# Start-up loads moved to the sync queue, one-time gate preparation deferred on the scalar engine, and phase-one step orders rearranged on the scalar and tensor engines

A Trainium2 kernel in raw Bass, reviewed for correctness before it was run.

## The reference

~~~python
import numpy as np
import jax
import jax.numpy as jnp
def _softmax(x, axis=-1):
    return jax.nn.softmax(x, axis=axis)
def _gelu(x):
    return jax.nn.gelu(x, approximate=True)
def _silu(x):
    return jax.nn.silu(x)
def _sigmoid(x):
    return jax.nn.sigmoid(x)
def _layernorm(x, axis=-1, eps=1e-05):
    m = jnp.mean(x, axis=axis, keepdims=True)
    v = jnp.var(x, axis=axis, keepdims=True)
    return (x - m) / jnp.sqrt(v + eps)
def _scatter_add(tgt, idx, src, axis=0):
    return tgt.at[idx].add(src)
def _segment_sum(src, seg, n):
    return jax.ops.segment_sum(src, seg, n)
kernel_name = 'mk_flamingo_gated_d1_seqx_r8_e623b3'
def setup_inputs(seed: int=0):
    np.random.seed(seed)
    _w = jnp.asarray
    def _rec_inputs():
        import jax
        import jax.numpy as jnp
        _rk = jax.random.key(seed)
        x = 7.22e-05 + 1 * jax.random.normal(jax.random.fold_in(_rk, 1), (64, 128, 128), jnp.float32)
        _lenS = 128 - jax.random.randint(jax.random.fold_in(_rk, 7), (64,), 0, max(1, 128 // 4) + 1, jnp.int32)
        _lenS2 = 120 - jax.random.randint(jax.random.fold_in(_rk, 8), (64,), 0, max(1, 120 // 4) + 1, jnp.int32)
        _ctx_1024P = jax.random.normal(jax.random.fold_in(_rk, 11), (64, 16, 128), jnp.float32)
        _ctx_1024c = jax.random.dirichlet(jax.random.fold_in(_rk, 511), 0.3 * jnp.ones((16,), jnp.float32), (64, 120))
        _ctx_1024t = jnp.einsum('bsk,bkd->bsd', _ctx_1024c, _ctx_1024P)
        _ctx_1024t = _ctx_1024t * jax.lax.rsqrt(jnp.mean(jnp.square(_ctx_1024t)) + 1e-12) * 0.953939
        ctx_1024 = 4.13588e-05 + 0.999923 * (_ctx_1024t + 0.3 * jax.random.normal(jax.random.fold_in(_rk, 611), (64, 120, 128), jnp.float32))
        _g = jax.random.normal(jax.random.fold_in(_rk, 9001), (2, 1), jnp.float32)
        _g = jnp.sign(_g) * jnp.maximum(jnp.abs(_g), 1.0) + (_g == 0) * 1.0
        g_xattn = _g[0]
        g_ffn = _g[1]
        return (x, ctx_1024, g_xattn, g_ffn)
    x, ctx_1024, g_xattn, g_ffn = _rec_inputs()
    def _L0_xattn_setup():
        import jax, jax.numpy as jnp
        import numpy as np
        import math
        B, S, H = (4, 256, 128)
        key = jax.random.key(seed)
        k1, k2, k3, k4 = jax.random.split(key, 4)
        queries = jax.random.normal(k1, (B, S, H), dtype=jnp.float32)
        keys = jax.random.normal(k2, (B, S, H), dtype=jnp.float32)
        values = jax.random.normal(k3, (B, S, H), dtype=jnp.float32)
        W_out = jax.random.normal(k4, (H, H), dtype=jnp.float32) * (1.0 / math.sqrt(H))
        b_out = jnp.zeros((H,), dtype=jnp.float32)
        return {'queries': queries, 'keys': keys, 'values': values, 'W_out': W_out, 'b_out': b_out}
    _L0_xattn_all = _L0_xattn_setup()
    _L0_xattn_in = {k: v for k, v in _L0_xattn_all.items() if k in ('W_out', 'b_out')}
    del _L0_xattn_all
    def _L0_ffn_setup():
        import jax, jax.numpy as jnp
        import numpy as np
        H = 128
        I = 256
        E = 8
        B, S = (2, 512)
        EPS = 1e-05
        INIT = 0.02
        def _layernorm(x, w, b):
            mu = jnp.mean(x, axis=-1, keepdims=True)
            var = jnp.mean(jnp.square(x - mu), axis=-1, keepdims=True)
            return (x - mu) * jax.lax.rsqrt(var + EPS) * w + b
        key = jax.random.key(seed)
        ks = jax.random.split(key, 9)
        return {'hidden_states': jax.random.normal(ks[0], (B, S, H), jnp.float32), 'ln_w': jnp.ones((H,), jnp.float32), 'ln_b': jnp.zeros((H,), jnp.float32), 'router_w': jax.random.normal(ks[1], (H, E), jnp.float32) * INIT, 'gate_w': jax.random.normal(ks[2], (E, H, I), jnp.float32) * INIT, 'up_w': jax.random.normal(ks[3], (E, H, I), jnp.float32) * INIT, 'down_w': jax.random.normal(ks[4], (E, I, H), jnp.float32) * INIT, 'sh_gate': jax.random.normal(ks[5], (H, I), jnp.float32) * INIT, 'sh_up': jax.random.normal(ks[6], (H, I), jnp.float32) * INIT, 'sh_down': jax.random.normal(ks[7], (I, H), jnp.float32) * INIT}
    _L0_ffn_all = _L0_ffn_setup()
    _L0_ffn_in = {k: v for k, v in _L0_ffn_all.items() if k in ('ln_w', 'ln_b', 'router_w', 'gate_w', 'up_w', 'down_w', 'sh_gate', 'sh_up', 'sh_down')}
    del _L0_ffn_all
    return {'x': x, 'ctx_1024': ctx_1024, 'g_xattn': g_xattn, 'g_ffn': g_ffn, 'L0_xattn_W_out': _L0_xattn_in['W_out'], 'L0_xattn_b_out': _L0_xattn_in['b_out'], 'L0_ffn_ln_w': _L0_ffn_in['ln_w'], 'L0_ffn_ln_b': _L0_ffn_in['ln_b'], 'L0_ffn_router_w': _L0_ffn_in['router_w'], 'L0_ffn_gate_w': _L0_ffn_in['gate_w'], 'L0_ffn_up_w': _L0_ffn_in['up_w'], 'L0_ffn_down_w': _L0_ffn_in['down_w'], 'L0_ffn_sh_gate': _L0_ffn_in['sh_gate'], 'L0_ffn_sh_up': _L0_ffn_in['sh_up'], 'L0_ffn_sh_down': _L0_ffn_in['sh_down']}
def reference(x, ctx_1024, g_xattn, g_ffn, L0_xattn_W_out, L0_xattn_b_out, L0_ffn_ln_w, L0_ffn_ln_b, L0_ffn_router_w, L0_ffn_gate_w, L0_ffn_up_w, L0_ffn_down_w, L0_ffn_sh_gate, L0_ffn_sh_up, L0_ffn_sh_down):
    import jax
    import jax.numpy as jnp
    def _L0_xattn_ref(queries, keys, values, W_out, b_out):
        import jax, jax.numpy as jnp
        import numpy as np
        import math
        B, S, H = (4, 256, 128)
        scale = 1.0 / math.sqrt(queries.shape[-1])
        scores = jnp.einsum('bqh,bkh->bqk', queries, keys) * scale
        distr = jax.nn.softmax(scores, axis=-1)
        out = jnp.einsum('bqk,bkh->bqh', distr, values)
        out = jnp.einsum('bqh,oh->bqo', out, W_out) + b_out
        return out
    def _L0_ffn_ref(hidden_states, ln_w, ln_b, router_w, gate_w, up_w, down_w, sh_gate, sh_up, sh_down):
        import jax, jax.numpy as jnp
        import numpy as np
        H = 128
        I = 256
        E = 8
        B, S = (2, 512)
        EPS = 1e-05
        INIT = 0.02
        def _layernorm(x, w, b):
            mu = jnp.mean(x, axis=-1, keepdims=True)
            var = jnp.mean(jnp.square(x - mu), axis=-1, keepdims=True)
            return (x - mu) * jax.lax.rsqrt(var + EPS) * w + b
        b, s, h = hidden_states.shape
        normed = _layernorm(hidden_states, ln_w, ln_b)
        xf = normed.reshape(-1, h)
        logits = xf @ router_w
        top_idx = jnp.argmax(logits, axis=-1)
        top_score = jax.nn.sigmoid(jnp.max(logits, axis=-1))
        def body(acc, ew):
            g, u, d, e = ew
            w = jnp.where(top_idx == e, top_score, 0.0)[:, None]
            xe = xf * w
            hmid = jax.nn.silu(xe @ g) * (xe @ u)
            return (acc + hmid @ d, None)
        routed, _ = jax.lax.scan(body, jnp.zeros_like(xf), (gate_w, up_w, down_w, jnp.arange(E)))
        shared = jax.nn.silu(xf @ sh_gate) * (xf @ sh_up) @ sh_down
        moe_out = (routed + shared).reshape(b, s, h)
        return hidden_states + moe_out
    x = x + jnp.tanh(g_xattn[0]) * _L0_xattn_ref(_layernorm(x, axis=-1), ctx_1024, ctx_1024, L0_xattn_W_out, L0_xattn_b_out)
    x = x + jnp.tanh(g_ffn[0]) * _L0_ffn_ref(_layernorm(x, axis=-1), L0_ffn_ln_w, L0_ffn_ln_b, L0_ffn_router_w, L0_ffn_gate_w, L0_ffn_up_w, L0_ffn_down_w, L0_ffn_sh_gate, L0_ffn_sh_up, L0_ffn_sh_down)
    return x
_drawn_inputs = setup_inputs
def setup_inputs(seed=0):
    import zlib
    import numpy as np
    out = dict(_drawn_inputs(seed))
    spreads = {'L0_xattn_b_out': (0.0, 0.1), 'L0_ffn_ln_w': (1.0, 0.6), 'L0_ffn_ln_b': (0.0, 0.8)}
    factors = {'L0_ffn_router_w': 3.861,
     'L0_ffn_gate_w': 3.584,
     'L0_ffn_up_w': 3.59,
     'L0_ffn_down_w': 3.602}
    for name, (base, spread) in spreads.items():
        noise = np.random.default_rng([zlib.crc32(name.encode()), seed]).standard_normal(out[name].shape)
        drawn = base * np.exp(spread * noise) if base else spread * noise
        out[name] = jnp.asarray(drawn.astype(out[name].dtype))
    for name, factor in factors.items():
        out[name] = (out[name] * factor).astype(out[name].dtype)
    return out
~~~

## The kernel before

This version passed the check below.

Parts that the change does not touch are left out, as marked.

~~~python
from contextlib import ExitStack
import concourse.bass as bass
from concourse import mybir
ALU = mybir.AluOpType
ACT = mybir.ActivationFunctionType
F32 = mybir.dt.float32
BF16 = mybir.dt.bfloat16
F32R = mybir.dt.float32r
I32 = mybir.dt.int32
AX_X = mybir.AxisListType.X
P = 128
EPS = 1e-5
GROUP = 4
RING = 4
def flamingo_kernel(nc, x, ctx_in, g_xattn, g_ffn, w_out, b_out, ln_w, ln_b, router_w,
                    gate_w, up_w, down_w, sh_gate, sh_up, sh_down, out):
    B, S, H = x.shape
    K = ctx_in.shape[1]
    E, _, I = gate_w.shape
    assert S == P and H == P and K < P and B % (GROUP * RING) == 0 and I == 2 * P
    GROUPS = B // GROUP
    PAIRS = GROUPS // 2
    PT = 2 * GROUP
    TOKENS = B * S
    CHUNKS = I // P
    REGION = TOKENS + P
    TILE_PAIRS = (TOKENS // P + E) // 2
    TILES = 2 * TILE_PAIRS
    BODY = 2 * RING
    assert TILE_PAIRS % RING == 0 and E <= 8 and BODY <= 8
    Z_ROOT, LN_ROOT, Z_BIAS, EXP_LG, TOKEN = H, H + 1, H + 2, H + 3, H + 4
    ROW = H + 5
    NO_TOKEN = 1 << 20
    WEIGHTS = 6
    SMALL = 16 * 5
    CONSTS = 10
    scratch = nc.dram_tensor("sorted_rows", [E * REGION + P, ROW], F32).ap()
# ... lines 38 to 40 left out
    with ExitStack() as stack:
        def sb(name, shape, dt=F32):
            return stack.enter_context(nc.sbuf_tensor(name, shape, dt))
        def sem(name):
            return stack.enter_context(nc.semaphore(name))
        banks = [stack.enter_context(nc.psum_tensor(f"bank{i}", [P, 512], F32)) for i in range(8)]
# ... lines 47 to 49 left out
        expert_rev = sb("expert_rev", [P, E])
        gates = sb("gates", [P, 2])
        tanh_g = sb("tanh_g", [P, 2])
        w_out_sb = sb("w_out_sb", [P, H])
        w_out_t = sb("w_out_t", [P, H])
        bias_raw = sb("bias_raw", [P, H])
        lnw = sb("lnw", [P, 1])
        lnb = sb("lnb", [P, 1])
        router = sb("router", [P, E])
        gate_up = sb("gate_up", [P, E + 1, 2 * I])
        gate_up_hi = sb("gate_up_hi", [P, E + 1, 2 * I], F32R)
# ... lines 61 to 81 left out
        probsT = sb("probsT", [P, GROUP * P])
        vals = sb("vals", [P, 2, GROUP * H])
        x1 = sb("x1", [P, 2, GROUP, H])
        z_st = sb("z_st", [P, GROUP, 6])
# ... lines 86 to 139 left out
        s_const0 = sem("s_const0")
        s_small = sem("s_small")
        s_big = sem("s_big")
        s_tanh = sem("s_tanh")
        s_woT = sem("s_woT")
        s_wo = sem("s_wo")
        s_gu_hi, s_gu_lo = sem("s_gu_hi"), sem("s_gu_lo")
        s_down = sem("s_down")
# ... lines 148 to 163 left out
        s_elg, s_token = sem("s_elg"), sem("s_token")
        s_gates = sem("s_gates")
        sent = [sem(f"sent{i}") for i in range(RING)]
        s_tab = sem("s_tab")
# ... lines 168 to 173 left out
        s_zT2_ps, s_xfT2, s_xf_lo = sem("s_zT2_ps"), sem("s_xfT2"), sem("s_xf_lo")
        s_gur, s_gus, s_ar, s_as = sem("s_gur"), sem("s_gus"), sem("s_ar"), sem("s_as")
        s_hr, s_hs, s_hT_ps, s_hT = sem("s_hr"), sem("s_hs"), sem("s_hT_ps"), sem("s_hT")
        s_dn, s_res = sem("s_dn"), sem("s_res")
        stored = [sem(f"stored{i}") for i in range(RING)]
        b_n1T, b_ctxT, b_sc, b_val, b_pT, b_att, b_zT, b_lg = banks
        lg_ps = b_lg[:, 0:PT * E].rearrange("p (t e) -> p t e", e=E)
        rank_ps = b_lg[:, 128:128 + (PT + 1) * E].rearrange("p (t e) -> p t e", e=E)
        b_zT2, b_hT, b_dn = banks[0], banks[1], banks[6]
        b_gur, b_gus = banks[2:4], banks[4:6]
        gus_v = [b[:, :].rearrange("p (m t) -> p m t", m=CHUNKS) for b in b_gus]
        def after(u, c, least):
            return not isinstance(u, int) or RING * u + c >= least
        def run_steps(eng, step, last, first_looped, end_looped):
            for t in range(first_looped):
                step(0, t)
            with eng.Fori(first_looped // RING, end_looped // RING) as u:
                for c in range(RING):
                    step(u, c)
            for t in range(end_looped, last + 1):
                step(0, t)
        def chosen(u, c):
            return c % 2 == 1 and live(u, c - 5, GROUPS)
        def placed_pair(u, c):
            if isinstance(u, int) and c > GROUPS:
                return c - 5 if c % 2 == 1 else None
            return c - 6 if c % 2 == 0 and live(u, c - 6, GROUPS) else None
        def live(u, c, count):
            return not isinstance(u, int) or 0 <= RING * u + c < count
        block = stack.enter_context(nc.Block())
        @block.sync
        def _(sp):
            def load_group(u, c):
                g, slot = RING * u + c, c % RING
                if after(u, c, RING):
                    sp.wait_ge(s_x1, g - RING + 1)
                sp.dma_start(x_sb[:, slot], x_v[:, bass.ds(g * GROUP, GROUP), :]).then_inc(x_in[slot], 16)
                if after(u, c, RING):
                    sp.wait_ge(s_ctxT_ps, g - RING + 1)
                sp.dma_start(ctx_sb[0:K, slot], ctx_v[:, bass.ds(g * GROUP, GROUP), :]).then_inc(c_in[slot], 16)
            sp.dma_start(gates[:, 0:1], g_xattn.rearrange("(a h) -> a h", a=1).to_broadcast([P, 1])).then_inc(s_gates, 16)
            sp.dma_start(gates[:, 1:2], g_ffn.rearrange("(a h) -> a h", a=1).to_broadcast([P, 1])).then_inc(s_gates, 16)
            for c in range(RING):
                load_group(0, c)
            sp.wait_ge(s_const, CONSTS)
            sp.dma_start(scratch[E * REGION:E * REGION + P, :], filling[:, :]).then_inc(s_fill, 16)
            sp.dma_start(down_raw[:, 0:E], down_w.rearrange("e (c p) h -> p e c h", p=P)).then_inc(s_big, 16)
            sp.dma_start(down_raw[:, E], sh_down.rearrange("(c p) h -> p c h", p=P)).then_inc(s_big, 16)
            sp.dma_start(gate_up[:, 0:E, 0:I], gate_w.rearrange("e h i -> h e i")).then_inc(s_big, 16)
            sp.dma_start(gate_up[:, 0:E, I:2 * I], up_w.rearrange("e h i -> h e i")).then_inc(s_big, 16)
            sp.dma_start(gate_up[:, E, 0:I], sh_gate).then_inc(s_big, 16)
            sp.dma_start(gate_up[:, E, I:2 * I], sh_up).then_inc(s_big, 16)
            with sp.Fori(1, GROUPS // RING) as u:
                for c in range(RING):
                    load_group(u, c)
            sp.wait_ge(s_fill_row, 1)
            for e in range(E // 2):
                at = sp.value_load(fill_row[0:1, e:e + 1], min_val=0, max_val=E * REGION)
                sp.dma_start(scratch[bass.ds(at, P), :], filling[:, :]).then_inc(s_fill, 16)
            sp.wait_ge(s_fill, 16 * (E + 1))
            sp.wait_ge(s_table, 1)
            for slot in range(RING):
                sp.wait_ge(sent[slot], 16 * GROUP * (GROUPS // RING))
            def load_pair(u, c):
                n, slot = RING * u + c, c % RING
                if after(u, c, RING):
                    sp.wait_ge(s_base, n - RING + 1)
                    sp.wait_ge(s_zT2_ps, n - RING + 1)
                    sp.wait_ge(s_scalars, n - RING + 1)
                    sp.wait_ge(s_table, 1)
                for i in range(2):
                    at = sp.value_load(tile_row[0:1, bass.ds(2 * n + i, 1)], min_val=0, max_val=E * REGION)
                    sp.dma_start(srow[:, slot, i], scratch[bass.ds(at, P), :]).then_inc(r_in[slot], 16)
            for c in range(RING):
                load_pair(0, c)
            with sp.Fori(1, TILE_PAIRS // RING) as u:
                for c in range(RING):
                    load_pair(u, c)
        @block.gpsimd
        def _(pool):
            pool.memset(ident[:, :], 0.0).then_inc(s_const0, 1)
            pool.memset(before[:, :], 1.0).then_inc(s_const0, 1)
            pool.memset(ones[:, :], 1.0).then_inc(s_const, 1)
# ... lines 257 to 283 left out
            def wait_reg(sem, count):
                if not isinstance(count, int):
                    count = pool.to_reg(count)
                    pool.wait_ge(s_const, CONSTS)
# ... lines 288 to 312 left out
                mine = rows_i[:, GROUP * slot:GROUP * slot + GROUP, TOKEN]
                pool.tensor_scalar(mine, mine, RING * GROUP * P, None, ALU.add).then_inc(s_token, 1)
            def step(u, c):
                if live(u, c - 7, GROUPS):
                    scatter(u, c - 7)
                if live(u, c - 8, GROUPS - RING):
                    next_tokens(u, c - 8)
                if live(u, c, GROUPS):
                    x_norm(u, c)
            run_steps(pool, step, GROUPS + 6, 2 * RING, GROUPS)
            def base_of(u, c):
                n, slot = RING * u + c, c % RING
                wait_reg(s_scalars, n + 1)
                if after(u, c, RING):
                    wait_reg(s_res, n - RING + 1)
                    wait_reg(stored[slot], 32 * (u + c // RING))
                pool.tensor_copy(token[:, slot, :], srow_i[:, slot, :, TOKEN])
                for i in range(2):
                    last = pool.tensor_scalar(base[:, slot, i, :], srow[:, slot, i, 0:H], z_scale[:, slot, i:i + 1],
                                              mean[:, slot, i:i + 1], ALU.mult, ALU.add)
                last.then_inc(s_base, 1)
            def store(u, c):
                n, slot = RING * u + c, c % RING
                wait_reg(s_res, n + 1)
                wait_reg(s_base, n + 1)
                for i in range(2):
                    pool.indirect_dma_start(
                        out=out_rows, out_offset=bass.IndirectOffsetOnAxis(ap=token[:, slot, i:i + 1], axis=0),
                        in_=res[:, slot, i, :], in_offset=None,
                        bounds_check=TOKENS - 1, oob_is_err=False).then_inc(stored[slot], 16)
            def step2(u, c):
                if live(u, c, TILE_PAIRS):
                    base_of(u, c)
                if live(u, c - 2, TILE_PAIRS):
                    store(u, c - 2)
            run_steps(pool, step2, TILE_PAIRS + 1, RING, TILE_PAIRS)
            for slot in range(RING):
                pool.wait_ge(stored[slot], 32 * (TILE_PAIRS // RING))
        @block.scalar
        def _(act):
            act.dma_start(w_out_sb[:, :], w_out).then_inc(s_small, 16)
            act.dma_start(bias_raw[:, :], b_out.rearrange("(a h) -> a h", a=1).to_broadcast([P, H])).then_inc(s_small, 16)
            act.dma_start(lnw[:, :], ln_w.rearrange("(h a) -> h a", a=1)).then_inc(s_small, 16)
            act.dma_start(lnb[:, :], ln_b.rearrange("(h a) -> h a", a=1)).then_inc(s_small, 16)
            act.dma_start(router[:, :], router_w).then_inc(s_small, 16)
            act.wait_ge(s_gates, 16 * 2)
            act.activation(tanh_g[:, :], gates[:, :], ACT.Tanh).then_inc(s_tanh, 1)
            act.preload_act_table_set("natural_log_exp_and_others")
            act.wait_ge(s_tanh, 1)
            act.wait_ge(s_small, SMALL)
            at = slice(K // 32 * 32, K + 1)
            for h in range(2):
                act.activation(vals[at, h, :].rearrange("p (j h) -> p j h", h=H),
                               bias_raw[at, :].rearrange("p (a h) -> p a h", a=1).to_broadcast([K + 1 - K // 32 * 32, GROUP, H]),
                               ACT.Copy, scale=tanh_g[at, 0:1]).then_inc(s_wo, 1)
            act.wait_ge(s_woT, 1)
            act.activation(w_out_t[:, :], b_sc[:, 0:H], ACT.Copy, scale=tanh_g[:, 0:1]).then_inc(s_wo, 1)
            def copy_n1(u, c):
                g = RING * u + c
                act.wait_ge(s_n1T_ps, g + 1)
                if after(u, c, 1):
                    act.wait_ge(s_sc, g)
                act.activation(n1T[:, :], b_n1T[:, :], ACT.Copy).then_inc(s_n1T, 1)
            def copy_context(u, c):
                g = RING * u + c
                act.wait_ge(s_ctxT_ps, g + 1)
                if after(u, c, 1):
                    act.wait_ge(s_val_ps, g)
                act.activation(ctxT[:, :], b_ctxT[:, 0:GROUP * K], ACT.Copy).then_inc(s_ctxT, 1)
            def affine(u, c):
                g = RING * u + c
                act.wait_ge(s_zT_ps, g + 1)
                if after(u, c, 1):
                    act.wait_ge(s_lg, g)
                act.activation(xfT[:, :], b_zT[:, :], ACT.Identity, bias=lnb[:, :], scale=lnw[:, :]).then_inc(s_xfT, 1)
            def copy_probs(u, c):
                g = RING * u + c
                act.wait_ge(s_pT_ps, g + 1)
                if after(u, c, 1):
                    act.wait_ge(s_att, g)
                act.activation(probsT[0:K + 1, :], b_pT[0:K + 1, :], ACT.Copy).then_inc(s_pT, 1)
            def copy_values(u, c):
                g = RING * u + c
                act.wait_ge(s_val_ps, g + 1)
                act.wait_ge(s_wo, 3)
                if after(u, c, 2):
                    act.wait_ge(s_att, g - 1)
                act.activation(vals[0:K, c % 2], b_val[0:K, :], ACT.Copy).then_inc(s_val, 1)
            def softmax_exp(u, c):
                g = RING * u + c
                act.wait_ge(s_max, g + 1)
                if after(u, c, 2):
                    act.wait_ge(s_pT_ps, g - 1)
                    act.wait_ge(s_inv, g - 1)
                for j in range(GROUP):
                    last = act.activation(probs[:, c % 2, j, 0:K], b_sc[:, j * K:(j + 1) * K], ACT.Exp,
                                          bias=neg_max[:, c % 2, j:j + 1],
                                          accum_out=probs[:, c % 2, j, K:K + 1])
                last.then_inc(s_prob, 1)
            def score_exp(u, c):
                p = 2 * u + c // 2
                half = PT * ((c // 2) % 2)
                act.wait_ge(s_lmax, p + 1)
                act.activation(rows[:, half:half + PT, EXP_LG], lg_max[:, :], ACT.Exp, scale=-1.0).then_inc(s_elg, 1)
            def first_roots(u, c, lo, hi):
                act.wait_ge(s_xsq if hi == 1 else s_zsq, RING * u + c + 1 if hi == 1 else RING * u + c - 2)
                act.activation(ln_sq[:, lo:hi, :], sq[:, c % 2, lo:hi, :], ACT.Ln).then_inc(s_lnsq, 1)
                act.wait_ge(s_lnsq, RING * u + c + 1)
                act.activation(root0[:, lo:hi, :], ln_sq[:, lo:hi, :], ACT.Exp, scale=-0.5).then_inc(s_root0, 1)
            def z_norm(u, c):
                g, slot, h = RING * u + c, c % RING, (c + 1) % 2
                act.wait_ge(s_zb, g + 1)
                if after(u, c, RING):
                    act.wait_ge(sent[slot], 16 * GROUP * (u + c // RING))
                for j in range(GROUP):
                    last = act.activation(rows[:, GROUP * slot + j, 0:H], x1[:, c % 2, j, :], ACT.Identity,
                                          bias=root[:, h, 3, j:j + 1], scale=root[:, h, 1, j:j + 1])
                last.then_inc(s_z, 1)
                act.activation(rows[:, GROUP * slot:GROUP * slot + GROUP, Z_ROOT:Z_BIAS + 1],
                               root[:, h, 1:4, :].rearrange("p r j -> p j r"), ACT.Copy).then_inc(s_zroot, 1)
            def step(u, c):
                if live(u, c - 4, GROUPS):
                    affine(u, c - 4)
                if live(u, c - 1, GROUPS):
                    copy_n1(u, c - 1)
                lo, hi = (0 if live(u, c, GROUPS) else 1), (3 if live(u, c - 3, GROUPS) else 1)
                if lo < hi:
                    first_roots(u, c, lo, hi)
                if live(u, c - 1, GROUPS):
                    copy_context(u, c - 1)
                if live(u, c - 2, GROUPS):
                    copy_probs(u, c - 2)
                if live(u, c - 3, GROUPS):
                    z_norm(u, c - 3)
                if live(u, c - 1, GROUPS):
                    copy_values(u, c - 1)
                    softmax_exp(u, c - 1)
                if chosen(u, c):
                    score_exp(u, c - 5)
            run_steps(act, step, GROUPS + 3, 2 * RING, GROUPS)
            act.preload_act_table_set("silu_and_others")
            act.wait_ge(s_big, 16 * WEIGHTS)
            for e in range(E + 1):
                act.activation(gate_up_hi[:, e], gate_up[:, e], ACT.Copy).then_inc(s_gu_hi, 1)
            act.wait_ge(s_fill_row, 1)
            for e in range(E // 2, E):
                at = act.value_load(fill_row[0:1, e:e + 1], min_val=0, max_val=E * REGION)
                act.dma_start(scratch[bass.ds(at, P), :], filling[:, :]).then_inc(s_fill, 16)
            act.activation(down[:, :, :, :], down_raw[:, :, :, :], ACT.Copy, scale=tanh_g[:, 1:2]).then_inc(s_down, 1)
            def affine2(u, c):
                n, h = RING * u + c, c % 2
                act.wait_ge(s_zT2_ps, n + 1)
                if after(u, c, 2):
                    act.wait_ge(s_gus, n - 1)
                act.activation(xf_hi[:, h], b_zT2[:, 0:2 * P], ACT.Identity, bias=lnb[:, :], scale=lnw[:, :])
                act.activation(xfT2[:, h], b_zT2[:, 0:2 * P], ACT.Identity, bias=lnb[:, :],
                               scale=lnw[:, :]).then_inc(s_xfT2, 1)
            def silus(u, c):
                n, slot = RING * u + c, c % RING
                act.wait_ge(s_score, n + 1)
                for i in range(2):
                    act.wait_ge(s_gur, 2 * n + i + 1)
                    if after(u, c, 1):
                        act.wait_ge(s_hr, 2 * n + i - 1)
                    act.activation(act_r[:, i], b_gur[i][:, 0:I], ACT.Silu,
                                   scale=score[:, slot, i:i + 1]).then_inc(s_ar, 1)
                act.wait_ge(s_gus, n + 1)
                if after(u, c, 1):
                    act.wait_ge(s_hs, n)
                act.activation(act_s[:, :, :], gus_v[0], ACT.Silu).then_inc(s_as, 1)
            def step2(u, c):
                if live(u, c, TILE_PAIRS):
                    affine2(u, c)
                if live(u, c - 1, TILE_PAIRS):
                    silus(u, c - 1)
            run_steps(act, step2, TILE_PAIRS, RING, TILE_PAIRS)
        @block.vector
        def _(dve):
# ... lines 491 to 502 left out
            def score_max(u, c):
                g = RING * u + c
                dve.wait_ge(s_sc, g + 1)
                if after(u, c, 2):
                    dve.wait_ge(s_prob, g - 1)
                dve.tensor_reduce(neg_max[:, c % 2], b_sc[:, 0:GROUP * K].rearrange("p (j k) -> p j k", k=K),
                                  AX_X, ALU.max, negate=True).then_inc(s_max, 1)
            def row_scale(u, c):
# ... lines 511 to 513 left out
            def residual(u, c, x_stats_done):
# ... lines 515 to 519 left out
                for j in range(GROUP):
                    if j == GROUP - 1 and x_stats_done is not None:
                        dve.wait_ge(s_xst, x_stats_done)
                    last = dve.scalar_tensor_tensor(x1[:, c % 2, j, :], b_att[:, j * H:(j + 1) * H],
# ... lines 524 to 540 left out
            def z_squares(u, c):
# ... lines 542 to 544 left out
                dve.tensor_scalar(sq[:, (c + 1) % 2, 2, :], var, EPS, None, ALU.add).then_inc(s_zsq, 1)
            def root_square(u, c, lo, hi):
                dve.wait_ge(s_root0, RING * u + c + 1)
                dve.tensor_tensor(root0_2[:, lo:hi, :], root0[:, lo:hi, :], root0[:, lo:hi, :], ALU.mult).then_inc(s_root02, 1)
            def root_error(u, c, lo, hi):
                dve.wait_ge(s_root02, RING * u + c + 1)
                dve.scalar_tensor_tensor(root_err[:, lo:hi, :], root0_2[:, lo:hi, :], -0.5, sq[:, c % 2, lo:hi, :],
                                         ALU.mult, ALU.mult).then_inc(s_rerr, 1)
            def root_refined(u, c, lo, hi):
                t = RING * u + c
                dve.wait_ge(s_rerr, t + 1)
                if after(u, c, 5):
                    dve.wait_ge(s_zroot, t - 4)
                dve.scalar_tensor_tensor(root[:, c % 2, lo:hi, :], root_err[:, lo:hi, :], 1.5, root0[:, lo:hi, :],
                                         ALU.add, ALU.mult).then_inc(s_root, 1)
            def x_scalars(u, c):
# ... lines 561 to 564 left out
            def z_scalars(u, c):
                h = (c + 1) % 2
                dve.wait_ge(s_root, RING * u + c + 4)
                dve.scalar_tensor_tensor(root[:, h, 3, :], z_mv[:, c % 2, :, 0], -1.0, root[:, h, 1, :],
                                         ALU.mult, ALU.mult).then_inc(s_zb, 1)
            rev = expert_rev[:, :].rearrange("p (a e) -> p a e", a=1).to_broadcast([P, PT, E])
            def over_experts(v):
                return v.rearrange("p (t a) -> p t a", a=1).to_broadcast([P, PT, E])
            def top_logit(u, c):
                p = 2 * u + c // 2
# ... lines 575 to 593 left out
            def places(u, c):
                p = 2 * u + c // 2
                dve.wait_ge(s_rank, p + 1)
                dve.wait_ge(s_free, p + 1)
                free = first_free[:, :].rearrange("p (a e) -> p a e", a=1).to_broadcast([P, PT, E])
                dve.tensor_tensor(place[:, :, :], rank_ps[:, 0:PT, :], free, ALU.add).then_inc(s_place, 1)
            def next_free(u, c):
# ... lines 601 to 615 left out
            def step(u, c):
                has_x, has_z, has_scores = live(u, c, GROUPS), live(u, c - 3, GROUPS), live(u, c - 1, GROUPS)
                choice = chosen(u, c)
                pair = placed_pair(u, c)
                at_end = isinstance(u, int) and c > GROUPS
                between = choice and not at_end
                place_now = pair is not None and not at_end
                if has_z:
                    row_scale(u, c - 3)
                if has_x:
                    x_stats(u, c)
                if has_z:
                    residual(u, c - 3, RING * u + c + 1 if has_x else None)
                if has_x:
                    if not has_z:
                        dve.wait_ge(s_xst, c + 1)
                    x_moments(u, c)
                if has_z:
                    z_stats(u, c - 3)
                if has_z and not has_x:
                    dve.wait_ge(s_zst, c - 2)
                if has_x:
                    x_square(u, c, RING * u + c - 2 if has_z else None)
                if has_z:
                    z_moments(u, c - 3)
# ... lines 641 to 644 left out
                if place_now:
                    next_free(u, pair)
                    position(u, pair)
                    row_numbers(u, pair)
                lo, hi = (0 if has_x else 1), (3 if has_z else 1)
                if lo < hi:
                    root_square(u, c, lo, hi)
                    if between:
                        top_logit(u, c - 5)
                    root_error(u, c, lo, hi)
                    if between:
                        hits(u, c - 5)
                    root_refined(u, c, lo, hi)
                    if between:
                        hits_reversed(u, c - 5)
# ... lines 660 to 667 left out
                if between:
                    choose(u, c - 5)
                if choice and not between:
                    for part in (top_logit, hits, hits_reversed, first_hit, choose):
                        part(u, c - 5)
                if pair is not None and not place_now:
                    for part in (places, next_free, position, row_numbers):
                        part(u, pair)
# ... lines 676 to 681 left out
            NT = TOKENS // P
            dve.wait_ge(s_free, PAIRS + 1)
            dve.tensor_copy(fill_row[:, :], first_free[:, :]).then_inc(s_fill_row, 1)
            link(dve.tensor_tensor(counts[:, :], first_free[:, :], region_at[:, :], ALU.subtract))
            link(dve.tensor_tensor(over[:, :, :], counts[:, :].rearrange("p (e a) -> p e a", a=1).to_broadcast([P, E, NT]),
                                   steps128[:, :].rearrange("p (a n) -> p a n", a=1).to_broadcast([P, E, NT]), ALU.is_gt))
            link(dve.tensor_reduce(n_tiles[:, :], over[:, :, :], AX_X, ALU.add))
            link(dve.tensor_copy(cum[:, 0, :], n_tiles[:, :]))
            for i, d in enumerate((1, 2, 4)):
                link(dve.tensor_copy(cum[:, i + 1, 0:d], cum[:, i, 0:d]))
                link(dve.tensor_tensor(cum[:, i + 1, d:E], cum[:, i, d:E], cum[:, i, 0:E - d], ALU.add))
            cums = cum[:, 3, :].rearrange("p (a e) -> p a e", a=1).to_broadcast([P, TILES, E])
            link(dve.tensor_tensor(past[:, :, :], tile_no[:, :].rearrange("p (t a) -> p t a", a=1).to_broadcast([P, TILES, E]),
                                   cums, ALU.is_ge))
            link(dve.tensor_reduce(tile_e[:, :], past[:, :, :], AX_X, ALU.add))
# ... lines 697 to 703 left out
            link(dve.tensor_tensor(placed[:, :, :], tile_a[:, :].rearrange("p (w i) -> p w i", i=BODY),
                                   bit_place[:, :].rearrange("p (a i) -> p a i", a=1).to_broadcast([P, TILES // BODY, BODY]),
                                   ALU.mult))
            link(dve.tensor_reduce(body_experts_f[:, :], placed[:, :, :], AX_X, ALU.add))
# ... lines 708 to 713 left out
            def scalars(u, c):
                n, slot = RING * u + c, c % RING
                col = [srow[:, slot, :, at] for at in range(ROW)]
                dve.wait_ge(r_in[slot], 32 * (u + c // RING + 1))
                if after(u, c, 1):
                    dve.wait_ge(s_scalars, n)
                dve.tensor_scalar(exp_lg1[:, :], col[EXP_LG], 1.0, None, ALU.add)
                dve.reciprocal(z_len[:, :], col[Z_ROOT])
                dve.tensor_scalar(ln_factor[:, :], col[LN_ROOT], tanh_g[:, 1:2], 1.0, ALU.mult, ALU.add).then_inc(s_part, 1)
                dve.wait_ge(s_part, n + 1)
                if after(u, c, RING):
# ... lines 725 to 772 left out
        def _(pe):
            pe.wait_ge(s_const, CONSTS)
            pe.wait_ge(s_small, SMALL)
            pe.transpose(b_sc[:, 0:H], w_out_sb[:, :], ident[:, :]).then_inc(s_woT, 1)
            pe.wait_ge(s_wo, 3)
            def transposes(u, c):
                g, slot = RING * u + c, c % RING
# ... lines 780 to 799 left out
            def scores(u, c):
# ... lines 801 to 805 left out
                for j in range(GROUP):
                    last = pe.matmul(b_sc[:, j * K:(j + 1) * K], n1T[:, j * P:(j + 1) * P],
                                     ctxT[:, j * K:(j + 1) * K], start=True, stop=True)
                last.then_inc(s_sc, 1)
            def values(u, c):
# ... lines 811 to 814 left out
                for j in range(GROUP):
                    last = pe.matmul(b_val[0:K, j * H:(j + 1) * H], ctxT[:, j * K:(j + 1) * K], w_out_t[:, :],
                                     start=True, stop=True)
                last.then_inc(s_val_ps, 1)
            def logits(u, c):
                g = RING * u + c
                p = 2 * u + c // 2
                pe.wait_ge(s_xfT, g + 1)
                if after(u, c, 2) and c % 2 == 0:
                    pe.wait_ge(s_free, p + 1)
                for j in range(GROUP):
                    last = pe.matmul(lg_ps[:, (c % 2) * GROUP + j, :], xfT[:, j * P:(j + 1) * P], router[:, :],
                                     start=True, stop=True)
                last.then_inc(s_lg, 1)
            def probs_transposes(u, c):
                g = RING * u + c
                pe.wait_ge(s_prob, g + 1)
                if after(u, c, 1):
                    pe.wait_ge(s_pT, g)
                for j in range(GROUP):
                    last = pe.transpose(b_pT[0:K + 1, j * P:(j + 1) * P], probs[:, c % 2, j, :], ident[:, :])
                last.then_inc(s_pT_ps, 1)
            def attend(u, c):
                g = RING * u + c
                pe.wait_ge(s_pT, g + 1)
                pe.wait_ge(s_val, g + 1)
                if after(u, c, 1):
                    pe.wait_ge(s_x1, g)
                for j in range(GROUP):
                    last = pe.matmul(b_att[:, j * H:(j + 1) * H], probsT[0:K + 1, j * P:(j + 1) * P],
                                     vals[0:K + 1, c % 2, j * H:(j + 1) * H], start=True, stop=True)
                last.then_inc(s_att, 1)
            def ranks(u, c):
                p = 2 * u + c // 2
                pe.wait_ge(s_hot, p + 1)
                pe.wait_ge(s_free, p + 1)
                pe.matmul(rank_ps, before[:, :], onehot[:, :, :], start=True, stop=False)
                for t in range(PT):
                    later = PT - t
                    last = pe.matmul(rank_ps[:, t + 1:PT + 1, :], ones[:, :],
                                     onehot[:, t:t + 1, :].to_broadcast([P, later, E]),
                                     start=False, stop=(t == PT - 1))
                last.then_inc(s_rank, 1)
            def step(u, c):
                if live(u, c - 1, GROUPS):
                    transposes(u, c - 1)
                if c % 2 == 0 and live(u, c - 6, GROUPS):
                    ranks(u, c - 6)
                if live(u, c - 4, GROUPS):
                    z_transposes(u, c - 4)
                if live(u, c - 2, GROUPS):
                    probs_transposes(u, c - 2)
                if live(u, c - 4, GROUPS):
                    logits(u, c - 4)
                if live(u, c - 1, GROUPS):
                    scores(u, c - 1)
                if live(u, c - 1, GROUPS):
                    values(u, c - 1)
                if live(u, c - 2, GROUPS):
                    attend(u, c - 2)
                if isinstance(u, int) and c == GROUPS + 3:
                    ranks(u, c - 5)
            run_steps(pe, step, GROUPS + 3, 2 * RING, GROUPS)
            pe.wait_ge(s_table, 1)
            def z_transpose(u, c):
                n, slot = RING * u + c, c % RING
                pe.wait_ge(r_in[slot], 32 * (u + c // RING + 1))
                if after(u, c, 1):
                    pe.wait_ge(s_xfT2, n)
                for i in range(2):
                    last = pe.transpose(b_zT2[:, i * P:(i + 1) * P], srow[:, slot, i, 0:H], ident[:, :])
                last.then_inc(s_zT2_ps, 1)
            def experts_of_body(u):
                word = pe.value_load(body_experts[0:1, bass.ds(u, 1)], min_val=0, max_val=8 ** BODY - 1)
                return [[(word >> 3 * (2 * c + i)) & 7 for i in range(2)] for c in range(RING)]
            def gate_and_up(u, c, experts):
                n, h = RING * u + c, c % 2
                if isinstance(u, int) and c == 0:
                    pe.wait_ge(s_gu_lo, E + 1)
                    pe.wait_ge(s_down, 1)
                pe.wait_ge(s_xf_lo, n + 1)
                for i in range(2):
                    tile = slice(i * P, (i + 1) * P)
                    if after(u, c, 1):
                        pe.wait_ge(s_hr, 2 * n + i - 1)
                    for k, (xf, w) in enumerate(((xf_hi, gate_up_lo), (xf_lo, gate_up_hi), (xf_hi, gate_up_hi))):
                        last = pe.matmul(b_gur[i][:, :], xf[:, h, tile],
                                         w[:, bass.ds(experts[i], 1), :].rearrange("p a n -> p (a n)"),
                                         start=(k == 0), stop=(k == 2))
                    last.then_inc(s_gur, 1)
                if after(u, c, 1):
                    pe.wait_ge(s_hs, n)
                for bank in range(2):
                    for m in range(CHUNKS):
                        at = slice(bank * I + m * P, bank * I + (m + 1) * P)
                        for k, (xf, w) in enumerate(((xf_hi, gate_up_lo), (xf_lo, gate_up_hi), (xf_hi, gate_up_hi))):
                            last = pe.matmul(gus_v[bank][:, m, :], w[:, E, at], xf[:, h], start=(k == 0), stop=(k == 2))
                last.then_inc(s_gus, 1)
            def hidden_transposes(u, c):
                n = RING * u + c
# ... lines 915 to 917 left out
                for i in range(2):
                    for m in range(CHUNKS):
                        at = i * I + m * P
                        last = pe.transpose(b_hT[:, at:at + P], hid_r[:, i, m * P:(m + 1) * P], ident[:, :])
                last.then_inc(s_hT_ps, 1)
            def down_products(u, c, experts):
# ... lines 924 to 956 left out
_INS = ["x", "ctx_1024", "g_xattn", "g_ffn", "L0_xattn_W_out", "L0_xattn_b_out", "L0_ffn_ln_w", "L0_ffn_ln_b",
        "L0_ffn_router_w", "L0_ffn_gate_w", "L0_ffn_up_w", "L0_ffn_down_w", "L0_ffn_sh_gate", "L0_ffn_sh_up",
        "L0_ffn_sh_down"]
def kernel(**inputs):
# ... lines 961 to 966 left out
    for name in _INS:
        a = np.ascontiguousarray(inputs[name])
        arrays[f"in_{name}"] = a
        args.append(nc.dram_tensor(f"in_{name}", a.shape, mb.dt.from_np(a.dtype), kind="ExternalInput").ap())
    shape = tuple(inputs["x"].shape)
    args.append(nc.dram_tensor("out_0", shape, mb.dt.float32, kind="ExternalOutput").ap())
# ... lines 973 to 976 left out
~~~

## The change

The change shortens the start of the kernel and trims waits in the first phase. The small weights are now loaded from the SP queue, interleaved with the first token groups, so the first group's statistics can begin at once. The scalar engine preloads the Ln/Exp table immediately and does the first reciprocal root before its one-time tanh, bias and output-weight preparation. Within each step the scalar engine now copies the context and the transposed probabilities before the roots, and the tensor engine issues the attention product before the next group's value product.

~~~diff
--- before.py
+++ after.py
@@ -210,11 +210,18 @@
                 sp.dma_start(x_sb[:, slot], x_v[:, bass.ds(g * GROUP, GROUP), :]).then_inc(x_in[slot], 16)
                 if after(u, c, RING):
                     sp.wait_ge(s_ctxT_ps, g - RING + 1)
                 sp.dma_start(ctx_sb[0:K, slot], ctx_v[:, bass.ds(g * GROUP, GROUP), :]).then_inc(c_in[slot], 16)
+            load_group(0, 0)
             sp.dma_start(gates[:, 0:1], g_xattn.rearrange("(a h) -> a h", a=1).to_broadcast([P, 1])).then_inc(s_gates, 16)
             sp.dma_start(gates[:, 1:2], g_ffn.rearrange("(a h) -> a h", a=1).to_broadcast([P, 1])).then_inc(s_gates, 16)
-            for c in range(RING):
+            sp.dma_start(w_out_sb[:, :], w_out).then_inc(s_small, 16)
+            load_group(0, 1)
+            sp.dma_start(bias_raw[:, :], b_out.rearrange("(a h) -> a h", a=1).to_broadcast([P, H])).then_inc(s_small, 16)
+            sp.dma_start(lnw[:, :], ln_w.rearrange("(h a) -> h a", a=1)).then_inc(s_small, 16)
+            sp.dma_start(lnb[:, :], ln_b.rearrange("(h a) -> h a", a=1)).then_inc(s_small, 16)
+            sp.dma_start(router[:, :], router_w).then_inc(s_small, 16)
+            for c in range(2, RING):
                 load_group(0, c)
             sp.wait_ge(s_const, CONSTS)
             sp.dma_start(scratch[E * REGION:E * REGION + P, :], filling[:, :]).then_inc(s_fill, 16)
             sp.dma_start(down_raw[:, 0:E], down_w.rearrange("e (c p) h -> p e c h", p=P)).then_inc(s_big, 16)
@@ -349,25 +356,22 @@
             for slot in range(RING):
                 pool.wait_ge(stored[slot], 32 * (TILE_PAIRS // RING))
         @block.scalar
         def _(act):
-            act.dma_start(w_out_sb[:, :], w_out).then_inc(s_small, 16)
-            act.dma_start(bias_raw[:, :], b_out.rearrange("(a h) -> a h", a=1).to_broadcast([P, H])).then_inc(s_small, 16)
-            act.dma_start(lnw[:, :], ln_w.rearrange("(h a) -> h a", a=1)).then_inc(s_small, 16)
-            act.dma_start(lnb[:, :], ln_b.rearrange("(h a) -> h a", a=1)).then_inc(s_small, 16)
-            act.dma_start(router[:, :], router_w).then_inc(s_small, 16)
-            act.wait_ge(s_gates, 16 * 2)
-            act.activation(tanh_g[:, :], gates[:, :], ACT.Tanh).then_inc(s_tanh, 1)
             act.preload_act_table_set("natural_log_exp_and_others")
-            act.wait_ge(s_tanh, 1)
-            act.wait_ge(s_small, SMALL)
-            at = slice(K // 32 * 32, K + 1)
-            for h in range(2):
-                act.activation(vals[at, h, :].rearrange("p (j h) -> p j h", h=H),
-                               bias_raw[at, :].rearrange("p (a h) -> p a h", a=1).to_broadcast([K + 1 - K // 32 * 32, GROUP, H]),
-                               ACT.Copy, scale=tanh_g[at, 0:1]).then_inc(s_wo, 1)
-            act.wait_ge(s_woT, 1)
-            act.activation(w_out_t[:, :], b_sc[:, 0:H], ACT.Copy, scale=tanh_g[:, 0:1]).then_inc(s_wo, 1)
+            def prepare():
+                act.wait_ge(s_gates, 16 * 2)
+                act.activation(tanh_g[:, :], gates[:, :], ACT.Tanh).then_inc(s_tanh, 1)
+                act.preload_act_table_set("natural_log_exp_and_others")
+                act.wait_ge(s_tanh, 1)
+                act.wait_ge(s_small, SMALL)
+                at = slice(K // 32 * 32, K + 1)
+                for h in range(2):
+                    act.activation(vals[at, h, :].rearrange("p (j h) -> p j h", h=H),
+                                   bias_raw[at, :].rearrange("p (a h) -> p a h", a=1).to_broadcast([K + 1 - K // 32 * 32, GROUP, H]),
+                                   ACT.Copy, scale=tanh_g[at, 0:1]).then_inc(s_wo, 1)
+                act.wait_ge(s_woT, 1)
+                act.activation(w_out_t[:, :], b_sc[:, 0:H], ACT.Copy, scale=tanh_g[:, 0:1]).then_inc(s_wo, 1)
             def copy_n1(u, c):
                 g = RING * u + c
                 act.wait_ge(s_n1T_ps, g + 1)
                 if after(u, c, 1):
@@ -434,19 +438,22 @@
                 if live(u, c - 4, GROUPS):
                     affine(u, c - 4)
                 if live(u, c - 1, GROUPS):
                     copy_n1(u, c - 1)
-                lo, hi = (0 if live(u, c, GROUPS) else 1), (3 if live(u, c - 3, GROUPS) else 1)
-                if lo < hi:
-                    first_roots(u, c, lo, hi)
                 if live(u, c - 1, GROUPS):
                     copy_context(u, c - 1)
                 if live(u, c - 2, GROUPS):
                     copy_probs(u, c - 2)
+                lo, hi = (0 if live(u, c, GROUPS) else 1), (3 if live(u, c - 3, GROUPS) else 1)
+                if lo < hi:
+                    first_roots(u, c, lo, hi)
+                if isinstance(u, int) and c == 0:
+                    prepare()
                 if live(u, c - 3, GROUPS):
                     z_norm(u, c - 3)
                 if live(u, c - 1, GROUPS):
                     copy_values(u, c - 1)
+                if live(u, c - 1, GROUPS):
                     softmax_exp(u, c - 1)
                 if chosen(u, c):
                     score_exp(u, c - 5)
             run_steps(act, step, GROUPS + 3, 2 * RING, GROUPS)
@@ -867,12 +874,12 @@
                 if live(u, c - 4, GROUPS):
                     logits(u, c - 4)
                 if live(u, c - 1, GROUPS):
                     scores(u, c - 1)
+                if live(u, c - 2, GROUPS):
+                    attend(u, c - 2)
                 if live(u, c - 1, GROUPS):
                     values(u, c - 1)
-                if live(u, c - 2, GROUPS):
-                    attend(u, c - 2)
                 if isinstance(u, int) and c == GROUPS + 3:
                     ranks(u, c - 5)
             run_steps(pe, step, GROUPS + 3, 2 * RING, GROUPS)
             pe.wait_ge(s_table, 1)
~~~

## The check

The check is the build for the chip, then a run in the instruction-level simulator with its race detector on. The run must end, and the outputs must be finite and agree with the reference within bounds. The ways it can end:

A. it passes
B. a data race: two accesses to the same memory (SBUF, PSUM or DRAM) that nothing orders, a PSUM bank conflict among them
C. a semaphore race: a wait that different increments can meet, or an increment or clear that is not ordered with a wait and can change what the wait sees
D. deadlock or hang: instructions wait on each other for ever, whether the build finds the cycle, the simulator stops, or the run times out
E. NaN or inf turns up in an output or on the way
F. wrong values: finite, but they differ from the reference by more than the check allows
G. a read of memory that was never written or still holds another tile's data, or an access out of bounds
H. the build refuses the kernel: no space, an operand or instruction that the hardware rules do not allow, or a check of the builder such as low-precision accumulation
I. the chip stops the program with an error

## The review, before the run

**Start-up loads.** `s_small` still receives five increments of 16, all from SP, and its visible waits ask for `SMALL = 80`. `s_gates` gets 32 and is waited at 32. `load_group(0, 0)`, `(0, 1)` and `range(2, RING)` cover slots 0 to 3 once each, and `after(0, c, RING)` is false for all of them, so SP does not block before `s_const`. PE waits `s_small` before reading `w_out_sb` and `router`. ACT waits it in `prepare()` before reading `bias_raw`, and `affine` first reads `lnw`/`lnb` at step 4.

**`prepare()` inside step 0.** `run_steps` unrolls t = 0..7 and 16..19 with `u` equal to the integer 0, and `c == 0` occurs once. The `Fori` iterations have a non-integer `u`. So `s_tanh` reaches 1 and `s_wo` reaches 3, as before.

A cycle is possible only if `first_roots(0, 0, 0, 1)` needed PE. It waits `s_xsq >= 1`, which DVE gives from `x_in[0]` and Pool's `s_const`, without PE. PE holds at `s_wo >= 3`, but its `w_out` transpose needs only `s_const` and `s_small`. Pool's `x_norm(0)` needs step 0's root, which is already issued. ACT first needs a group transpose at step 1. This is closed.

`s_root0` no longer implies that preparation is done. The readers of its outputs are covered: PE waits `s_wo`, `attend` waits `s_val`, and DVE's `tanh_g` read is in phase two.

**Activation tables.** Tanh now runs between two preloads of the Ln/Exp set. Tanh had no explicit preload before either, so a load is placed for it automatically. The second preload restores the set before steps 1 and up. This is the least visible assumption, and a builder objection here is a small risk.

**ACT reorder, step t.**
- `copy_context(t-1)` waits for `transposes(t-1)` and `s_val_ps >= t-1`, from PE step t-1.
- `copy_probs(t-2)` waits for `probs_transposes(t-2)`, whose `s_prob` comes from ACT step t-1, and for `s_att >= t-2`, from PE step t-1.
- On PE these transposes precede `logits`, so they need nothing from DVE step t's roots. On even t, `ranks(t-6)` needs `s_hot` from DVE step t-1.
- `logits(t-4)` on even t waits `s_free` from `next_free`, which DVE issues before `root_square`. Delaying `first_roots` therefore closes no loop.
- `affine` stays first, so DVE's `top_logit` between `root_square` and `root_error` still gets its logits.

**PE reorder.** `attend(t-2)` needs three things:
- `s_pT >= t-1`, from `copy_probs` in ACT step t, now ahead of the roots;
- `s_val >= t-1`, from ACT step t-1;
- `s_x1 >= t-2`, from `residual(t-3)`, early in DVE step t, which itself needs `attend(t-3)` from PE step t-1.

`values(t-1)` follows, and `copy_values(t-1)` comes late in ACT step t. There is no cycle.

**Buffers.**
- `ctxT` is rewritten after `s_val_ps`. `values` still follows `scores` on PE, so that count still covers both readers.
- `vals` has two halves. `copy_values(t-1)` waits `s_att >= t-2`, covering `attend(t-3)` on the same half; `attend(t-2)` uses the other.
- `probsT` is guarded by `s_att`, `b_att` by `s_x1`, and `b_sc` during preparation by `s_wo`.
- `root0`, `ln_sq` and `sq` keep their DVE handshakes; no other reader relied on the old position of `first_roots`.
- `attend` and `values` write different PSUM banks, each with `start=True, stop=True`, so no accumulation group is split.

**Tail.** At step 16, `first_roots(…, 1, 3)` waits `s_zsq >= 14`. At step 17, `copy_probs(15)` needs `softmax_exp(15)` from step 16, and `attend(15)` needs `residual(14)`, early in DVE step 17. DVE's `places(12)` at the end of step 17 needs `ranks(12)`, first in PE step 18, with `s_free >= 7` already given. This drains.

**Numerics.** No operand, dtype or formula changes.

Least trusted place: the cross-engine order of ACT's `copy_probs` → `first_roots` against PE's `attend` → `values`. Some DVE and PE waits there are not shown.

Chances: A 0.89, B 0.04, C 0.01, D 0.03, E 0.003, F 0.01, G 0.007, H 0.008, I 0.002.
Forecast: A.

## The result

The version passed the check.

## Which parts matter

Each of these was run through the same check:

- the change without its part at lines 214 to 216 (from `sp.dma_start(gates[:, 0:1], g_xattn.rearrange("(a h) -> a h", a=1).to_`) of the kernel before: deadlocked ("DeadlockException: Deadlock detected! / simulate(): machine quiescent with 23 timeline(s) still parked — deadlock: /   core 0 I-1059: parked on SemWait { wait: SyncWait { sync_type: semaphore, id: 102, ant_name: Some("s_small"), wait_mode: sem_ge_imm, wait_value: Some(80), wait_reg: None }, receive_overhead_ns: 8 }")
- the change without its part at lines 438 to 440 (from `lo, hi = (0 if live(u, c, GROUPS) else 1), (3 if live(u, c - 3, GROUPS`) of the kernel before: failed with a data race ("RaceCondition: Single-core race (core 0) / WRITE(ln_sq) without proper synchronization with prior op READ(ln_sq) which is Activation instruction #2, but this WRITE is only synchronized with Activation instructions through #1. / Prior Instruction I-1058 : ACT Activation wait:S[s_lnsq]>=1 out=[dt.float32@root0_set:[[12, 128], [1, 4]]] in=[dt.float32@ln_sq_set:[[12, 128], [1, 4]], 0, -0.5, 0] func=ActivationFunctionType.Exp  update:S[s_root0]++1")

## Why

The change moves producers and reorders in-order queues. It needs every awaited semaphore count still to be reached, no queue to wait for something issued later behind its own wait, and each reuse of a buffer to stay ordered.

**The small loads.** ACT's five starts are gone and SP has five in their place, each with `.then_inc(s_small, 16)`. That gives 5 × 16 = 80 = `SMALL`. The waiters shown are PE, at its second wait, and ACT, in `prepare()`.

The run without the SP part settles that the two edits belong together. ACT's starts were then deleted and nothing replaced them, so `s_small` had no producer at all. The run ended with a `SemWait` on `s_small` at 80. This is a missing producer, not a cycle.

**One call of `first_roots` per step.** The old call had to go when the new one came. With both kept, step 0 issues Ln and Exp at the old place and Ln again at the new one.

- The reported reader is the Exp with `wait:S[s_lnsq]>=1`, Activation instruction #2. Only one table preload precedes step 0 on ACT now, so #2 is step 0's Exp and #1 the Ln before it.
- The second Ln waits only for `s_xsq >= 1`, which says nothing about that Exp's read of `ln_sq`. Program order on ACT did not satisfy the race detector.

With one call per step, the next Ln is ordered behind the Exp through DVE. The Exp of step t increments `s_root0`, and `root_square` of step t waits `s_root0 >= t + 1`. DVE issues `x_square` and the z squares of step t+1 after that, and ACT's next Ln waits `s_xsq` or `s_zsq`. Moving the call within the ACT step leaves this chain as it was.

**`prepare()` in step 0.** `isinstance(u, int) and c == 0` holds once: the unrolled trips are 0 to 7 and 16 to 19, all with `u = 0`. It adds 2 + 1 to `s_wo`, which PE waits at 3 before its steps and `copy_values` before its write.

- ACT's only waits ahead of it are in `first_roots`: `s_xsq >= 1`, which comes from the first x group through DVE, and its own `s_lnsq`.
- PE's transpose of `w_out_sb` precedes PE's `s_wo` wait, so `s_woT` arrives.
- Slip (not run): at `c == 1`, ACT would stop first in `copy_n1(0)` for a group transpose. PE issues that behind `pe.wait_ge(s_wo, 3)`, and the increments would come later in ACT's order: a deadlock.
- Slip (not run): without the `isinstance` test, each looped trip would prepare again and copy `b_sc`, by then holding scores, into `w_out_t`.

**`attend` before `values` on PE.** `attend(t-2)` waits for `s_pT >= t - 1`, which ACT step t gives in `copy_probs(t-2)`. `values(t-1)` comes next on PE, and ACT reads it in `copy_values(t-1)`, after `copy_probs`. The orders agree.

Slip (not run): with `copy_values` ahead of `copy_probs`, ACT would wait for `values`, which sits behind `attend` on PE. `attend` would wait for `copy_probs`, which sits behind ACT's wait.

**Roots later in the ACT step.** `copy_context(t-1)` needs `transposes(t-1)`, first in PE step t, and `values(t-2)` of PE step t-1. `copy_probs(t-2)` needs `probs_transposes(t-2)`, which PE step t issues before `logits`, and `attend(t-3)` of PE step t-1. In the lines shown neither needs what DVE does after `root_square` of step t, so waiting for them before the roots closes no loop there.

**Not settled.** The two partial runs test only the pairing of a removal with an addition. No run isolates the PE swap, the place of `prepare()`, or the moves of `copy_context` and `copy_probs`. For those there is the pass of the whole and the reading above.

## On a chip

The pass does not show whether the simulator models activation tables: `Tanh` now sits between two preloads of the same set, and the Trainium skill's "ScalarE: Activation LUTs" says that a function missing from the active set gives wrong values without a fault, which the back end normally prevents by inserting a load. Whether that load is placed here on a chip, and whether the new order saves time, rests on nothing shown.

## The review in hindsight

The forecast was right. The deciding step was the start-up trace: "A cycle is possible only if `first_roots(0, 0, 0, 1)` needed PE", closed by `s_xsq` coming through DVE from the first x group and by PE's `w_out` transpose standing before its `s_wo` wait. The count of `s_small` at five increments of 16 was the right one too; the run without SP's part stops on exactly that wait.

One real weakness: "`root0`, `ln_sq` and `sq` keep their DVE handshakes" was stated without a line. `ln_sq` is the buffer in which a leftover second call raced. The chain that protects it is `s_root0`, then `root_square`, then the next step's `s_xsq` or `s_zsq`, and it holds only for one call per step. The review did not say that this depends on the old call being removed. The least trusted place it named, `copy_probs` and `first_roots` against `attend` and `values`, held.

## What to carry to other kernels

When DMA starts move to another queue, check that the starts removed and the starts added give the same semaphore total; a removal without its counterpart leaves a wait that nothing can meet. When a block moves within a step, make sure that the old copy is gone, because a scratch buffer may be protected only by a handshake that runs once per step through another engine. Two instructions in order on one engine were not enough for the race detector: the later write of `ln_sq` needed a semaphore path from the earlier read.
